# A change to a kernel

A Trainium2 kernel in raw Bass. Each change is traced through the code before it is run; then its result is given, and at the end why.

## The inputs

From the reference program:

~~~python
kernel_name = 'mk_gnn_resnorm_d1_gnn_r32_179265'
_drawn_inputs = setup_inputs
def setup_inputs(seed: int=0):
    np.random.seed(seed)
    _w = jnp.asarray
    def _rec_inputs():
        import jax
        import jax.numpy as jnp
        _gk = jax.random.key(seed)
        x = -0.0003713 + 1 * jax.random.normal(jax.random.fold_in(_gk, 1), (3125, 128), jnp.float32)
        src = jax.random.randint(jax.random.fold_in(_gk, 2), (50000,), 0, 3125, jnp.int32)
        dst = jax.random.randint(jax.random.fold_in(_gk, 3), (50000,), 0, 3125, jnp.int32)
        _o = jnp.argsort(dst, stable=True)
        src = src[_o]
        dst = dst[_o]
        return (x, src, dst)
    x, src, dst = _rec_inputs()
    def _L0_gnn_setup():
        import jax, jax.numpy as jnp
        import numpy as np
        N_NODES = 3125
        N_EDGES = 18750
        H = 128
        NUM_STEPS = 5
        key = jax.random.key(seed)
        ks = jax.random.split(key, 8)
        s = 0.05
        return {'x': jax.random.normal(ks[0], (N_NODES, H), dtype=jnp.float32), 'edge_index': jax.random.randint(ks[1], (2, N_EDGES), 0, N_NODES, dtype=jnp.int64), 'W_msg': jax.random.normal(ks[2], (H, H), dtype=jnp.float32) * s, 'b_msg': jax.random.normal(ks[3], (H,), dtype=jnp.float32) * s, 'W_ih': jax.random.normal(ks[4], (3 * H, H), dtype=jnp.float32) * s, 'W_hh': jax.random.normal(ks[5], (3 * H, H), dtype=jnp.float32) * s, 'b_ih': jax.random.normal(ks[6], (3 * H,), dtype=jnp.float32) * s, 'b_hh': jax.random.normal(ks[7], (3 * H,), dtype=jnp.float32) * s}
    _L0_gnn_all = _L0_gnn_setup()
    _L0_gnn_in = {k: v for k, v in _L0_gnn_all.items() if k in ('W_msg', 'b_msg', 'W_ih', 'W_hh', 'b_ih', 'b_hh')}
    del _L0_gnn_all
    return {'x': x, 'src': src, 'dst': dst, 'L0_gnn_W_msg': _L0_gnn_in['W_msg'], 'L0_gnn_b_msg': _L0_gnn_in['b_msg'], 'L0_gnn_W_ih': _L0_gnn_in['W_ih'], 'L0_gnn_W_hh': _L0_gnn_in['W_hh'], 'L0_gnn_b_ih': _L0_gnn_in['b_ih'], 'L0_gnn_b_hh': _L0_gnn_in['b_hh']}
def setup_inputs(seed=0):
    import zlib
    import numpy as np
    out = dict(_drawn_inputs(seed))
    spreads = {}
    factors = {}
    for name, (base, spread) in spreads.items():
        noise = np.random.default_rng([zlib.crc32(name.encode()), seed]).standard_normal(out[name].shape)
        drawn = base * np.exp(spread * noise) if base else spread * noise
        out[name] = jnp.asarray(drawn.astype(out[name].dtype))
    for name, factor in factors.items():
        out[name] = (out[name] * factor).astype(out[name].dtype)
    return out
~~~

## The kernel

This version passes the check below. Parts that the changes do not touch are left out, as marked.

~~~python
from contextlib import ExitStack
import concourse.bass as bass
from concourse import mybir
ALU = mybir.AluOpType
ACT = mybir.ActivationFunctionType
F32 = mybir.dt.float32
F32R = mybir.dt.float32r
BF16 = mybir.dt.bfloat16
F16 = mybir.dt.float16
I32 = mybir.dt.int32
U8 = mybir.dt.uint8
P = 128
H = 128
STEPS = 5
EPS = 1e-5
ROUND = 1.5 * 2.0 ** 23
GROUP = 16
RANGES = P // GROUP
PLANES = 3
WIN = 320
HALF = 64
REPEAT = 128
BANKS = 8
BANK = 512
COLS = 5
KEYS = 6
HIGH, LOW = 6, 22
DUP = 2
LEGS = 7
HOTS = 3
STAGED = 8
LATE = 4
SLOTS = 10
LINE = 32
LOG_256 = 5.545177444479562
SCALE = 32.0
MOST_SQUARES = 2.0 ** 14
MOST_X = 2.0 ** 7
MOST_MESSAGE = 65000.0
R_BANK, Z_BANK, IN_BANK, HN_BANK = 0, 1, 2, 7
AGG_BANKS = (4, 5)
MSG_BANKS = (3, 6)
COUNT_BANKS = (6, 7)
LATE_BANK = 6
W_MSG_BANK, W_BANK = 5, 3
X_BANKS = (3, 2, 3, 3, 3, 3, 3)
SLOT_BANKS = (0, 1, 2)
KEY_BANKS = (6, 7)
MSG_BANKS_FIRST = (4, 5)
ROWS_BANK, SUM_BANK = 0, 3
ROW_BANKS = (1, 7)
SOONER = 5
LOWS_FIRST, LOWS_SOONER = 2, 4
X_SOONER = 4
TILES_SOONER = 4
REST_AT, W_AT = 1, 4
SPREAD_AT, USE_AT = 7, 9
STORED_TOO = (0, 3)
GATES_AT = 6
GATES_AT_END = 4
BY_ACT = (2, 5, 8, 11)
def gnn_kernel(nc, x, src, dst, w_msg, b_msg, w_ih, w_hh, b_ih, b_hh, out):
    N = x.shape[0]
    E = src.shape[0]
    KT = -(-N // P)
    GT = P // GROUP
    TAIL = N - (KT - 1) * P
    GLAST = -(-TAIL // GROUP)
    KLAST = GLAST * GROUP
    PT = GT // 2
    FULL_PAIRS = (KT - 1) * PT
    PAIRS = KT * PT
    NP = (KT - 1) * P + KLAST
    LW = NP // LEGS
    CW = -(-NP // (PLANES * RANGES * 4)) * 4
    WORDS = RANGES * CW
    WIDE = (LEGS - 1) * LW
    DR = 125
    DW = E // DR
    UNITS = -(-KT // 2)
    PIECES = UNITS
    FB = NP // BANKS
    SIDES = 2
# ... lines 84 to 87 left out
    with ExitStack() as ctx:
        def sb(name, shape, dt):
            return ctx.enter_context(nc.sbuf_tensor(name, shape, dt))
        def sem(name):
            return ctx.enter_context(nc.semaphore(name))
        def lines(size):
            return -(-size // LINE) * LINE
        ARENA = lines(nc.sbuf_base)
        end = [0]
        def at(name, shape, dt, offset):
            size = 1 if dt == U8 else 2 if dt in (BF16, F16) else 4
            for n in shape[1:]:
                size *= n
            end[0] = max(end[0], offset + lines(size))
            return nc.alloc_sbuf_tensor_at(name, shape, dt, offset=ARENA + offset)
        class Row:
            def __init__(self, offset):
                self.offset = offset
            def next(self, name, shape, dt):
                size = 2 if dt in (BF16, F16) else 4
                for n in shape[1:]:
                    size *= n
                tensor = at(name, shape, dt, self.offset)
                self.offset += lines(size)
                return tensor
        kept = Row(0)
        A = kept.next("A", [P, KT, WORDS], I32)
# ... lines 115 to 118 left out
        AT_WORK = kept.offset
# ... lines 120 to 122 left out
        AT_HOTS = counting.offset
# ... lines 124 to 139 left out
        def work(name):
            return later.next(name, [P, LW], F32)[:, :]
# ... lines 142 to 146 left out
        AT_FIRST = apart.offset
# ... lines 148 to 176 left out
        def gen(name, n, dt=F32):
            return general.next(name, [P, n], dt)[:, :]
# ... lines 179 to 194 left out
        PS = ctx.enter_context(nc.psum_tensor("PS", [P, BANKS, BANK], F32))
# ... lines 196 to 198 left out
        ones = small[:, 8:9]
        minus = small[:, 9:10]
# ... lines 201 to 204 left out
        before = small[0:PAIRS, 17:19]
        start_f = small[0:PAIRS, 19:21]
        matched = small[0:PAIRS, 21:22]
        repeats = small[0:PAIRS, 22:24]
# ... lines 209 to 212 left out
        w_sum = small[:, 36:37]
        b_sum = small[:, 37:38]
        too_much = small[:, 38:40]
# ... lines 216 to 218 left out
        flag = small[0:1, 33:34].bitcast(I32)
        def span(flat, b):
            return flat[:, b * LW:(b + 1) * LW]
        def segments(lo, hi):
            found = []
            while lo < hi:
                a, w = divmod(lo, WORDS)
                n = min(hi - lo, WORDS - w)
                found.append((a, w, w + n, lo))
                lo += n
            return found
        def width(u):
            return min(2, KT - 2 * u)
        def tiles_of(u):
            return slice(2 * u, 2 * u + width(u))
        b_in, bmsg_in, x_in = sem("b_in"), sem("bmsg_in"), [sem(f"x_in{i}") for i in range(X_SOONER)]
        ends_in, edges_in, w_msg_in, w_in = sem("ends_in"), sem("edges_in"), sem("w_msg_in"), sem("w_in")
        tail_zeroed, zeroed, consts_made, keys_zeroed, lines_made = (
            sem(n) for n in ("tail_zeroed", "zeroed", "consts_made", "keys_zeroed", "lines_made"))
        prep_chain = sem("prep_chain")
        below_made, at_row_made, rows_counted, edges_kept, rows_picked, starts_set = (
            sem(n) for n in ("below_made", "at_row_made", "rows_counted", "edges_kept", "rows_picked", "starts_set"))
        slots_kept_too, w_msg_turned, w_msg_kept = sem("slots_kept_too"), sem("w_msg_turned"), sem("w_msg_kept")
        src_in, win_dst_in = sem("src_in"), sem("win_dst_in")
        planes_made, planes_kept, keys_kept, factors_made = (
            sem(n) for n in ("planes_made", "planes_kept", "keys_kept", "factors_made"))
        slots_made, slots_turned, slots_kept = sem("slots_made"), sem("slots_turned"), sem("slots_kept")
        distance_made, matched_made, repeats_made, matched_summed, flag_set = (
            sem(n) for n in ("distance_made", "matched_made", "repeats_made", "matched_summed", "flag_set"))
        bmsg_scaled, b_high_made, b_two_made, bounds_made, squares_made, limits_made = (
            sem(n) for n in ("bmsg_scaled", "b_high_made", "b_two_made", "bounds_made", "squares_made", "limits_made"))
        w_turned, w_kept, x_turned, x_kept = (sem(n) for n in ("w_turned", "w_kept", "x_turned", "x_kept"))
# ... lines 251 to 272 left out
        messages = nc.dram_tensor("messages", (N, H), F32, kind="Internal").ap()
        MU = -(-KT // 4)
        dst_2d = dst.rearrange("(a b) -> a b", b=DW)
        src_2d = src.rearrange("(a b) -> a b", b=DW)
        def by_tile(nodes, tiles, a, z):
            return nodes[a * P:z * P, :].rearrange("(k p) h -> p k h", p=P), tiles[:, a:z, :]
        def last_tile(nodes, tiles):
            return nodes[(KT - 1) * P:N, :], tiles[0:TAIL, KT - 1, :]
        COLS_OF = ((0, 1, 2), (2, 3, 4))
        def sides(p):
            return range(2 if p < FULL_PAIRS else 1)
        W_PARTS = (range(0, 4), range(4, 6))
        PLANE_AT, LOW_AT, HIGH_AT, KEY_AT = range(4)
        def placing(p, side):
            k, q = divmod(p, PT)
            row = side * P // 2 + q * GROUP
            return (A[row:row + GROUP, k, :].rearrange("c (r w) -> c r w", r=RANGES),
                    stage[:, p % STAGED, side % len(sides(p)), :])
        def landed(k):
            return 16 * (GT - len(STORED_TOO)) * (k // 2 + 1)
        def landed_too(k):
            return 16 * len(STORED_TOO) * (k // 2 + 1)
        SPREADS = tuple(segments(0, WIDE))
        SPREAD_FOR = tuple(max(i for i, s in enumerate(SPREADS) if s[3] < (j + 1) * LW) + 1 for j in range(LEGS - 1))
        ITEMS = tuple((k, j) for k in range(KT) for j in range(LEGS - 1))
        def items_until(p):
            return max(0, p - USE_AT) * (LEGS - 1) // PT
        CASTS = tuple((k, i) for k in range(KT) for i in range(len(SPREADS)))
        def casts_until(p):
            k, n = divmod(max(0, p - SPREAD_AT), PT)
            return len(SPREADS) * k + min(n, len(SPREADS))
        EARLY = 8
        BEFORE_GATES = 3
        IN_FIRST = {2: (0,), 4: (1, 2), 6: (3, 4)}
        AT_PIECE = {7: (10,), 8: (11,), 9: (12,)}
        AT_PIECE_FIRST = {1: (5,), 2: (6,), 3: (7,), 6: (8, 9), 7: (10,), 8: (11,), 9: (12,)}
        def leg_of(p):
            return min(p, NP - 1) // LW
        def unit_needs(u):
            return leg_of(2 * P * (u + 1) - 1) + 1
        def late_units(t):
            return range(5 if t == 1 else EARLY + 2, UNITS)
        SEQUENCE = tuple((t, b, e) for t in range(1, STEPS) for b in range(LEGS) for e in range(PIECES))
        SLOT_OF = {at_piece: n for n, at_piece in enumerate(SEQUENCE)}
        MADE, USED = {}, {}
# ... lines 318 to 329 left out
        def slot_free(at_piece):
            n = SLOT_OF[at_piece]
            return USED[SEQUENCE[n - SLOTS]] if n >= SLOTS else None
        def expansions(at_piece):
            t, b, e = at_piece
            for a, w, z, lo in segments(b * LW, (b + 1) * LW):
                o = lo - b * LW
                yield (ring[:, SLOT_OF[at_piece] % SLOTS, 0:width(e), o:o + z - w],
                       A_bytes[:, tiles_of(e), w:z, a])
        ENDS = [0] + [min((b + 1) * LW // P, KT) for b in range(LEGS - 1)] + [KT]
        QUADS = tuple(range(ENDS[b], ENDS[b + 1]) for b in range(LEGS))
        RES_DONE = tuple(ENDS[1:])
        assert all(len(q) <= 4 for q in QUADS)
        def rows(k):
            return KLAST if k == KT - 1 else P
        def messages_of(t, i):
            if t == 0:
                return PS[:, msg_bank(t, i), 0:2 * H].rearrange("p (k h) -> p k h", k=2)
            return msg32[:, (t * UNITS + i) % 2, :, :]
        def msg_bank(t, i):
            return (MSG_BANKS_FIRST if t == 0 else MSG_BANKS)[(t * UNITS + i) % 2]
        block = ctx.enter_context(nc.Block())
        @block.sync
        def _(sp):
            with nc.allow_non_contiguous_dma(reason="the last edge of each row, 125 numbers"):
                sp.dma_start(ends[0:DR, 0:1], dst_2d[:, DW - 1:DW]).then_inc(ends_in, 16)
            sp.dma_start(edges_dst[0:DR, :], dst_2d).then_inc(edges_in, 16)
            for i in range(X_SOONER - 1):
                nodes, tiles = by_tile(x, y, 4 * i, 4 * i + 4)
                sp.dma_start(tiles, nodes).then_inc(x_in[i], 16)
            for a, z in ((12, 18), (18, KT - 1)):
                nodes, tiles = by_tile(x, y, a, z)
                sp.dma_start(tiles, nodes).then_inc(x_in[-1], 16)
            sp.wait_ge(tail_zeroed, 1)
            nodes, tile = last_tile(x, y)
            sp.dma_start(tile, nodes).then_inc(x_in[-1], 16)
            sp.dma_start(w_raw[:, 0:3, :], w_ih.rearrange("(g p) h -> p g h", p=P)).then_inc(w_in, 16)
            sp.dma_start(w_raw[:, 3:6, :], w_hh.rearrange("(g p) h -> p g h", p=P)).then_inc(w_in, 16)
# ... lines 368 to 393 left out
        def _(pool):
# ... lines 395 to 440 left out
            with pool.Else():
# ... lines 442 to 444 left out
                def hold_wait(n):
                    pool.wait_ge(gs_idle, n)
                    nc.gpsimd.tensor_tensor(g_idle[:, 1:2], g_idle[:, 0:1], g_idle[:, 0:1], ALU.add).then_inc(gs_idle, 1)
                nc.gpsimd.memset(g_idle[:, 0:1], 0.0).then_inc(gs_idle, 1)
                with pool.Fori(0, STEPS) as t:
# ... lines 450 to 459 left out
        def _(pe):
            def message(t, u):
                n_before = t * UNITS + u
                if t > 0:
                    pe.wait_ge(h_ready, (t - 1) * LEGS + unit_needs(u))
                    if n_before >= UNITS + 2:
                        pe.wait_ge(msg32_ready, n_before - UNITS - 1)
                else:
                    pe.wait_ge(x_kept, u // 2 + 1)
                    if u >= 2:
                        pe.wait_ge(parts_ready, u - 1)
                    pe.matmul(PS[:, msg_bank(t, u), 0:width(u) * H], ones_two[0:2, :],
                              b_two[0:2, :].unsqueeze(1).to_broadcast([2, width(u), H]), start=True, stop=False,
                              skip_group_check=True)
                for k in range(2 * u, 2 * u + width(u)):
                    for side in range(2 if k == KT - 1 else 1):
                        n = rows(k)
                        mm = pe.matmul(PS[side * n:(side + 1) * n, msg_bank(t, u), k % 2 * H:(k % 2 + 1) * H],
                                       hT[:, k * P:k * P + n], wT[:, 6, :], start=t > 0, stop=True, skip_group_check=t == 0)
                mm.then_inc(msg_made, 1)
            def turn_nodes(i):
                if i >= 2:
                    pe.wait_ge(x_kept, i - 1 if i < X_SOONER - 1 else i)
                for k in range(4 * i, min(4 * i + 4, KT)):
                    n = rows(k)
                    mm = pe.transpose(PS[:, X_BANKS[i], (k % 4) * P:(k % 4) * P + n], y[0:n, k, :], ident[0:n, 0:n])
                mm.then_inc(x_turned, 1)
            def turn_weights(i):
                pe.wait_ge(w_in, 32)
                pe.wait_ge(x_kept, -(-KT // 4))
                if i:
                    pe.wait_ge(w_kept, i)
                for n, g in enumerate(W_PARTS[i]):
                    mm = pe.transpose(PS[:, W_BANK, n * P:(n + 1) * P], w_raw[:, g, :], ident[:, :])
                mm.then_inc(w_turned, 1)
            def turn_back(g):
                if g >= 2:
                    pe.wait_ge(y_made, g - 1)
                for n, k in enumerate(QUADS[g]):
                    mm = pe.transpose(PS[0:rows(k), MSG_BANKS[g % 2], n * P:(n + 1) * P],
                                      hT[:, k * P:k * P + rows(k)], ident[:, :])
                mm.then_inc(out_turned, 1)
            pe.wait_ge(consts_made, 1)
            pe.wait_ge(below_made, 1)
            for s in range(SIDES):
                mm = pe.matmul(PS[0:PAIRS, ROWS_BANK, s:s + 1], below[0:DR, s, 0:PAIRS], ones[0:DR, :], start=True, stop=True)
            mm.then_inc(rows_counted, 1)
            pe.wait_ge(edges_kept, 1)
            pe.wait_ge(at_row_made, 1)
# ... lines 509 to 514 left out
            for i in range(2):
                pe.wait_ge(x_in[i], 16)
                turn_nodes(i)
                if i == 0:
# ... lines 519 to 522 left out
            for i, slots in enumerate((plane, low, high, key)):
# ... lines 524 to 527 left out
                for bank, c in (tuple((SLOT_BANKS[i], c) for c in range(COLS)) if i < KEY_AT else
                                tuple((KEY_BANKS[side], c) for side in range(SIDES) for c in COLS_OF[side])):
                    edges = slots[0:PAIRS, :, :].rearrange("p s w -> p (s w)")[:, c * P:(c + 1) * P]
                    mm = pe.transpose(PS[:, bank, c * PAIRS:(c + 1) * PAIRS], edges, ident[0:PAIRS, 0:PAIRS])
                mm.then_inc(slots_turned, 1)
                if i == PLANE_AT:
                    pe.wait_ge(x_in[2], 16)
                    turn_nodes(2)
                if i == LOW_AT:
                    pe.wait_ge(x_in[-1], 48)
                    turn_nodes(X_SOONER - 1)
            for u in range(LOWS_SOONER, SOONER):
                message(0, u)
            pe.wait_ge(x_kept, X_SOONER)
            pe.wait_ge(matched_made, 1)
            pe.wait_ge(repeats_made, 1)
            pe.wait_ge(limits_made, 1)
            for i in range(2):
                pe.matmul(PS[0:1, SUM_BANK, 0:1], too_much[:, i:i + 1], minus, start=(i == 0), stop=False)
            pe.matmul(PS[0:1, SUM_BANK, 0:1], matched, ones[0:PAIRS, :], start=False, stop=False)
            for s in range(SIDES):
                mm = pe.matmul(PS[0:1, SUM_BANK, 0:1], repeats[:, s:s + 1], minus[0:PAIRS, :], start=False, stop=(s == 1))
            mm.then_inc(matched_summed, 1)
            pe.wait_ge(flag_set, 1)
            fast = pe.value_load(flag, min_val=0, max_val=1)
            with pe.If(fast == 1):
                def count(p):
                    if p >= 2:
                        pe.wait_ge(count_kept, p - 1)
                    pe.wait_ge(hots_ready, p + 1)
                    for side in sides(p):
                        for n, c in enumerate(COLS_OF[side]):
                            mm = pe.matmul(PS[:, COUNT_BANKS[p % 2], side * CW:(side + 1) * CW],
                                           hot_key[:, p % HOTS, :, 3 * side + n], hot_row[:, p % HOTS, c, :],
                                           start=(n == 0), stop=(n == 2))
                    mm.then_inc(counted, 1)
                def both_parts(k, bank, moving):
                    last = 1 if k == KT - 1 else 2
                    for part in range(last):
                        mm = pe.matmul(PS[:, bank, 0:LW], parts[:, k, part, :], moving, start=(k == 0 and part == 0),
                                       stop=(k == KT - 1), skip_group_check=True)
                    return mm
                def wide(k, j):
                    if j == 0:
                        pe.wait_ge(parts_ready, k // 2 + 1)
                    if (k, MSG_BANKS_FIRST[0]) == (0, j):
                        pe.wait_ge(parts_ready, UNITS)
                    pe.wait_ge(spread_made, k * len(SPREADS) + SPREAD_FOR[j])
                    return both_parts(k, j, spread[:, k % 2, j * LW:(j + 1) * LW])
                def last_leg(k):
                    pe.wait_ge(late_made, k + 1)
                    return both_parts(k, LATE_BANK, late[:, k % LATE, :])
# ... lines 580 to 633 left out
                def product(t, b, e):
                    at_piece = (t, b, e)
                    pe.wait_ge(*MADE[at_piece])
                    for k in range(2 * e, 2 * e + width(e)):
                        last = 1 if k == KT - 1 else 2
                        for part in range(last):
                            mm = pe.matmul(PS[:, AGG_BANKS[(t * LEGS + b) % 2], 0:LW], parts[:, k, part, :],
                                           ring[:, SLOT_OF[at_piece] % SLOTS, k % 2, :],
                                           start=(k == 0 and part == 0), stop=(k == KT - 1))
                    mm.then_inc(USED[at_piece][0], 1)
# ... lines 644 to 673 left out
            with pe.Else():
# ... lines 675 to 681 left out
                with pe.Fori(0, STEPS) as t:
# ... lines 683 to 700 left out
                    for r in range(BANKS):
                        mm = pe.matmul(PS[:, r, 0:FB], g_zero, g_iota[:, 0:FB], start=False, stop=True,
                                       skip_group_check=True)
                    mm.then_inc(gs_summed, 1)
                    pe.wait_ge(gs_agg_kept, t + 1)
                    for b in range(BANKS):
# ... lines 707 to 717 left out
        def _(act):
# ... lines 719 to 721 left out
            act.dma_start(bmsg[:, :], bass.AP(tensor=b_msg.tensor, offset=b_msg.offset,
                                              ap=[[0, P], [1, H]])).then_inc(bmsg_in, 16)
            with nc.allow_non_contiguous_dma(reason="biases to partitions, 384 numbers each"):
                act.dma_start(bih, b_ih.rearrange("(g p) -> p g", p=P)).then_inc(b_in, 16)
                act.dma_start(bhh, b_hh.rearrange("(g p) -> p g", p=P)).then_inc(b_in, 16)
            act.wait_ge(bmsg_in, 16)
            nc.scalar.activation(bmsg[:, :], bmsg[:, :], ACT.Copy, scale=SCALE).then_inc(bmsg_scaled, 1)
            act.wait_ge(edges_in, 16)
            nc.scalar.activation(edges_dst_r[0:DR, :], edges_dst[0:DR, :], ACT.Copy).then_inc(edges_kept, 1)
            act.wait_ge(bmsg_scaled, 1)
            nc.scalar.activation(b_two[0:2, :], bmsg[0:2, :], ACT.Copy).then_inc(b_high_made, 1)
            act.wait_ge(w_msg_turned, 1)
            nc.scalar.activation(wT[:, 6, :], PS[:, W_MSG_BANK, 0:P], ACT.Copy, scale=SCALE).then_inc(w_msg_kept, 1)
            nc.scalar.activation(squared[:, 0, :], w_raw[:, 6, :], ACT.Abs, accum_out=w_sum)
            act.wait_ge(bmsg_scaled, 1)
            nc.scalar.activation(squared[:, 1, :], bmsg[:, :], ACT.Abs, accum_out=b_sum).then_inc(bounds_made, 1)
            def sum_squares(i):
                a, z = ((0, 8), (8, 17), (17, KT))[i]
                for n in ((0, 1), (2, 3), ())[i]:
                    act.wait_ge(x_in[n], 48 if n == X_SOONER - 1 else 16)
                nc.scalar.activation(squared[:, 2 + a:2 + z, :], y[:, a:z, :], ACT.Square,
                                     accum_out=squares[:, i:i + 1]).then_inc(squares_made, 1)
            def keep_weights(i):
                g, n = W_PARTS[i][0], len(W_PARTS[i])
                act.wait_ge(w_turned, i + 1)
                nc.scalar.activation(wT[:, g:g + n, :], PS[:, W_BANK, 0:n * P].rearrange("p (g h) -> p g h", g=n),
                                     ACT.Copy).then_inc(w_kept, 1)
            def keep_nodes(i):
                lo, hi = 4 * i * P, min(4 * (i + 1) * P, NP)
                act.wait_ge(x_turned, i + 1)
                nc.scalar.activation(hT[:, lo:hi], PS[:, X_BANKS[i], 0:hi - lo], ACT.Copy).then_inc(x_kept, 1)
            def high_part(t, u):
                if t == 0:
                    act.wait_ge(msg_made, u + 1)
                else:
                    act.wait_ge(msg32_ready, (t - 1) * UNITS + u + 1)
                if width(u) == 2:
                    nc.scalar.activation(parts[:, 2 * u:2 * u + 2, 0, :], messages_of(t, u), ACT.Copy).then_inc(high_ready, 1)
                else:
                    nc.scalar.activation(parts[0:KLAST, KT - 1, 0, :], messages_of(t, u)[0:KLAST, 0, :], ACT.Copy)
                    nc.scalar.activation(parts[KLAST:P, KT - 1, 1, :], messages_of(t, u)[KLAST:P, 0, :],
                                         ACT.Copy).then_inc(high_ready, 1)
            def deviation(groups):
                for g in groups:
                    a, z = QUADS[g][0], QUADS[g][-1] + 1
                    act.wait_ge(quad_made, g + 1)
                    if z == KT:
                        nc.scalar.activation(std[0:KLAST, z - 1, 0:1], mv[0:KLAST, z - 1, 1:2], ACT.Sqrt, bias=eps[0:KLAST, :])
                        z -= 1
                    nc.scalar.activation(std[:, a:z, 0], mv[:, a:z, 1], ACT.Sqrt, bias=eps).then_inc(std_made, 1)
            keep_nodes(0)
            sum_squares(0)
            for u in range(2):
                high_part(0, u)
            keep_nodes(1)
            act.wait_ge(planes_made, 1)
            nc.scalar.activation(plane[0:PAIRS, :, :], whole_plane[0:PAIRS, :, :], ACT.Copy).then_inc(planes_kept, 1)
            for u in range(2, LOWS_SOONER):
                high_part(0, u)
            sum_squares(1)
            def turned(bank):
                return PS[:, bank, 0:COLS * PAIRS].rearrange("p (c n) -> p n c", c=COLS)
            def keep_slots(i, pairs, kept):
                to = (valT, lowT, highT)[i][:, :, :].rearrange("p (n c) d -> p n c d", c=COLS)[:, pairs, :, :]
                data = turned(SLOT_BANKS[i])[:, pairs, :].unsqueeze(3).to_broadcast([P, len(range(PAIRS)[pairs]), COLS, DUP])
                nc.scalar.activation(to, data, *((ACT.Exp, 0.0, LOG_256) if i == PLANE_AT else (ACT.Copy,))).then_inc(kept, 1)
            pairs_sooner, pairs_rest = slice(0, TILES_SOONER * PT), slice(TILES_SOONER * PT, PAIRS)
            act.wait_ge(slots_turned, PLANE_AT + 1)
            keep_slots(PLANE_AT, pairs_sooner, slots_kept)
            keep_nodes(2)
            sum_squares(2)
            act.wait_ge(slots_turned, LOW_AT + 1)
            keep_slots(LOW_AT, pairs_sooner, slots_kept)
            keep_nodes(X_SOONER - 1)
            act.wait_ge(consts_made, 3)
            act.wait_ge(slots_made, KEY_AT)
            nc.scalar.activation(apart_key[0:PAIRS, :, :], key[0:PAIRS, :, :], ACT.Abs, bias=key_mid[0:PAIRS, :]).then_inc(distance_made, 1)
            act.wait_ge(slots_turned, HIGH_AT + 1)
            keep_slots(HIGH_AT, pairs_sooner, slots_kept)
            act.wait_ge(distance_made, 1)
            nc.scalar.activation(apart_key[0:PAIRS, :, :], apart_key[0:PAIRS, :, :], ACT.Sign, scale=-1.0, bias=key_far[0:PAIRS, :],
                                 accum_out=matched).then_inc(matched_made, 1)
            act.wait_ge(keys_zeroed, 1)
            act.wait_ge(slots_turned, KEY_AT + 1)
            nc.scalar.activation(keyT[:, :, 0:2], turned(KEY_BANKS[0])[:, :, 0:2], ACT.Copy)
            nc.scalar.activation(keyT[0:HALF, :, 2], turned(KEY_BANKS[0])[0:HALF, :, 2], ACT.Copy).then_inc(slots_kept, 1)
            for u in range(LOWS_SOONER, SOONER):
                high_part(0, u)
            act.wait_ge(flag_set, 1)
            fast = act.value_load(flag, min_val=0, max_val=1)
            with act.If(fast == 1):
                def keep_count(p):
                    k, q = divmod(p, PT)
                    if k >= 2 and q == 0:
                        act.wait_ge(stored[k % 2], landed(k - 2))
                        act.wait_ge(stored_too[k % 2], landed_too(k - 2))
                    act.wait_ge(counted, p + 1)
                    n = len(sides(p))
                    nc.scalar.activation(stage[:, p % STAGED, 0:n, :],
                                         PS[:, COUNT_BANKS[p % 2], 0:n * CW].rearrange("p (s w) -> p s w", s=n),
                                         ACT.Copy).then_inc(count_kept, 1)
                def spread_bytes(k, i):
                    a, w, z, lo = SPREADS[i]
                    if i == 0:
                        act.wait_ge(stored[k % 2], landed(k))
                        act.wait_ge(stored_too[k % 2], landed_too(k))
                        if k >= 2:
                            act.wait_ge(spread_used, (LEGS - 1) * (k - 1))
                    nc.scalar.activation(spread[:, k % 2, lo:lo + z - w], A_bytes[:, k, w:z, a], ACT.Copy).then_inc(spread_made, 1)
# ... lines 831 to 844 left out
                for bank in (0, 2, 3, 5):
                    act.wait_ge(first_made, bank + 1)
                    nc.scalar.activation(first[:, bank * LW:(bank + 1) * LW], PS[:, bank, 0:LW], ACT.Copy, scale=1.0 / SCALE).then_inc(kept_by_act, 1)
                def keep_agg(t, b):
                    done = (t - 1) * LEGS + b
                    act.wait_ge(agg_made, done + 1)
                    if b >= 2 or t >= 2:
                        act.wait_ge(n_made, done + LEGS - 1)
                    nc.scalar.activation(agg[b % 2], PS[:, AGG_BANKS[(t * LEGS + b) % 2], 0:LW], ACT.Copy,
                                         scale=1.0 / SCALE).then_inc(agg_kept, 1)
                def sigmoids(t, b):
                    done = t * LEGS + b
                    act.wait_ge(rz_made, done + 1)
                    if done:
                        act.wait_ge(n_half, done)
                    nc.scalar.activation(gate_r, PS[:, R_BANK, 0:LW], ACT.Sigmoid, bias=brz[:, 0:1])
                    if done >= 2:
                        act.wait_ge(zd_made, done - 1)
                    nc.scalar.activation(gate_z[done % 2], PS[:, Z_BANK, 0:LW], ACT.Sigmoid, bias=brz[:, 1:2]).then_inc(rz_ready, 1)
                def candidate(t, b):
                    done = t * LEGS + b
                    act.wait_ge(pre_ready, done + 1)
                    if done:
                        act.wait_ge(h_ready, done)
                    nc.scalar.activation(cand, pre_n, ACT.Tanh, bias=bih[:, 2:3]).then_inc(cand_ready, 1)
                def expand(t, b, e):
                    at_piece = (t, b, e)
                    if slot_free(at_piece):
                        act.wait_ge(*slot_free(at_piece))
                    for to, data in expansions(at_piece):
                        last = nc.scalar.activation(to, data, ACT.Copy)
                    last.then_inc(made_by_act, 1)
# ... lines 877 to 949 left out
        def _(dve):
            order = [0]
            def link(ins):
                order[0] += 1
                ins.then_inc(prep_chain, 1)
                dve.wait_ge(prep_chain, order[0])
            def message(t, u):
                w = width(u)
                n_before = t * UNITS + u
                dve.wait_ge(msg_made, n_before + 1)
                if n_before >= UNITS + 2:
                    dve.wait_ge(parts_ready, n_before - 1)
                nc.vector.tensor_tensor(messages_of(t, u)[:, 0:w, :],
                                        PS[:, msg_bank(t, u), 0:w * H].rearrange("p (k h) -> p k h", k=w),
                                        bmsg[:, :].unsqueeze(1).to_broadcast([P, w, H]),
                                        ALU.add).then_inc(msg32_ready, 1)
            def low_part(t, u):
                dve.wait_ge(high_ready, t * UNITS + u + 1)
                if width(u) == 2:
                    nc.vector.tensor_tensor(parts[:, 2 * u:2 * u + 2, 1, :], messages_of(t, u),
                                            parts[:, 2 * u:2 * u + 2, 0, :], ALU.subtract).then_inc(parts_ready, 1)
                else:
                    nc.vector.tensor_tensor(parts[KLAST:P, KT - 1, 0, :], messages_of(t, u)[KLAST:P, 0, :],
                                            parts[KLAST:P, KT - 1, 1, :], ALU.subtract).then_inc(parts_ready, 1)
            def both(t, units):
                for u in units:
                    if u == units[0]:
                        message(t, u)
                    if u < units[-1]:
                        message(t, u + 1)
                    low_part(t, u)
# ... lines 981 to 998 left out
            def norm(groups):
                for g in groups:
# ... lines 1001 to 1007 left out
                    for k in QUADS[g]:
                        n = rows(k)
                        nc.vector.tensor_scalar(y[0:n, k, :], y[0:n, k, :], mv[0:n, k, 0:1], rstd[0:n, k, 0:1],
                                                ALU.subtract, ALU.mult).then_inc(res_made, 1)
            nc.vector.memset(ends[0:1, 1:2], -1)
            dve.wait_ge(consts_made, 1)
# ... lines 1014 to 1018 left out
            link(nc.vector.tensor_copy(ends_f, ends[0:DR, :]))
            nc.vector.tensor_scalar(below[0:DR, :, :], thr_row[0:DR, :, :], ends_f[:, 0:1], None, ALU.is_gt).then_inc(below_made, 1)
            dve.wait_ge(below_made, 1)
            nc.vector.scalar_tensor_tensor(out=at_row[0:DR, :, :], in0=thr_row[0:DR, :, :], scalar=ends_f[:, 1:2],
                                           in1=below[0:DR, :, :], op0=ALU.is_gt, op1=ALU.subtract).then_inc(at_row_made, 1)
            dve.wait_ge(consts_made, 2)
            dve.wait_ge(b_high_made, 1)
            link(nc.vector.tensor_tensor(b_rest[0:2, :], bmsg[0:2, :], b_two[0:2, :], ALU.subtract))
            link(nc.vector.tensor_scalar(b_rest[0:2, :], b_rest[0:2, :], ident[0:2, 1:2], None, ALU.mult))
            nc.vector.scalar_tensor_tensor(out=b_two[0:2, :], in0=b_two[0:2, :], scalar=ident[0:2, 0:1], in1=b_rest[0:2, :],
                                           op0=ALU.mult, op1=ALU.add).then_inc(b_two_made, 1)
            dve.wait_ge(rows_counted, 1)
            for s in range(SIDES):
                dve.wait_ge(rows_picked, s + 1)
                link(nc.vector.tensor_scalar(before_too[0:PAIRS, :], PS[0:PAIRS, ROW_BANKS[s], 0:DW], thr[:, s:s + 1], 0.0,
                                             ALU.is_lt, ALU.add, accum_out=before[:, s:s + 1]))
                link(nc.vector.scalar_tensor_tensor(out=start_f[:, s:s + 1], in0=PS[0:PAIRS, ROWS_BANK, s:s + 1], scalar=float(DW),
                                                    in1=before[:, s:s + 1], op0=ALU.mult, op1=ALU.add))
                nc.vector.tensor_scalar(start_i[:, s:s + 1], start_f[:, s:s + 1], float(E - WIN), None, ALU.min).then_inc(starts_set, 1)
            for u in range(LOWS_FIRST):
                low_part(0, u)
            nodes, groups_dst = win_src[0:PAIRS, :, :], win_dst[0:PAIRS, :, :]
            planes, words, all_lines, ranges, keys = (t[0:PAIRS, :, :] for t in (whole_plane, word, line, rng, key))
            dve.wait_ge(src_in, 32)
            nc.vector.tensor_scalar(planes, nodes, -(WORDS - 1) / 2, 1.0 / WORDS, ALU.add, ALU.mult).then_inc(planes_made, 1)
            dve.wait_ge(planes_made, 1)
            link(nc.vector.scalar_tensor_tensor(out=words, in0=planes, scalar=-float(WORDS), in1=nodes, op0=ALU.mult, op1=ALU.add))
            link(nc.vector.tensor_scalar(all_lines, words, -(LOW - 1) / 2, 1.0 / LOW, ALU.add, ALU.mult))
            nc.vector.scalar_tensor_tensor(out=low[0:PAIRS, :, :], in0=all_lines, scalar=-float(LOW), in1=words,
                                           op0=ALU.mult, op1=ALU.add).then_inc(slots_made, 1)
            link(nc.vector.tensor_scalar(ranges, all_lines, -(HIGH - 1) / 2, 1.0 / HIGH, ALU.add, ALU.mult))
            nc.vector.scalar_tensor_tensor(out=high[0:PAIRS, :, :], in0=ranges, scalar=-float(HIGH), in1=all_lines,
                                           op0=ALU.mult, op1=ALU.add).then_inc(slots_made, 1)
            dve.wait_ge(win_dst_in, 32)
            for s in range(SIDES):
                link(nc.vector.tensor_scalar(key[0:PAIRS, s, :], win_dst[0:PAIRS, s, :], thr[:, s:s + 1], float(RANGES),
                                             ALU.subtract, ALU.mult))
            nc.vector.scalar_tensor_tensor(out=keys, in0=ranges, scalar=1.0, in1=keys,
                                           op0=ALU.add, op1=ALU.add).then_inc(slots_made, 1)
            dve.wait_ge(bounds_made, 1)
            link(nc.vector.scalar_tensor_tensor(out=too_much[:, 1:2], in0=w_sum, scalar=MOST_X * SCALE, in1=b_sum,
                                                op0=ALU.mult, op1=ALU.add))
            link(nc.vector.tensor_scalar(too_much[:, 1:2], too_much[:, 1:2], MOST_MESSAGE, None, ALU.is_gt))
            dve.wait_ge(squares_made, 3)
            for i in range(1, 3):
                link(nc.vector.tensor_tensor(squares[:, 0:1], squares[:, 0:1], squares[:, i:i + 1], ALU.add))
            nc.vector.tensor_scalar(too_much[:, 0:1], squares[:, 0:1], MOST_SQUARES, None, ALU.is_gt).then_inc(limits_made, 1)
            for s in range(SIDES):
                last = nc.vector.scalar_tensor_tensor(out=word[0:PAIRS, s, 0:WIN - REPEAT], in0=win_dst[0:PAIRS, s, REPEAT:WIN],
                                                      scalar=0.0, in1=win_dst[0:PAIRS, s, 0:WIN - REPEAT], op0=ALU.add,
                                                      op1=ALU.is_equal, accum_out=repeats[:, s:s + 1])
            last.then_inc(repeats_made, 1)
            for u in range(LOWS_FIRST, LOWS_SOONER):
                low_part(0, u)
            def pairs_of(k):
                return slice(k * PT * COLS, (k + 1) * PT * COLS)
            def high_and_low(k):
                nc.vector.tensor_tensor(hot_high[:, k % 2, :, :, :],
                                        iota_high.unsqueeze(1).to_broadcast([P, PT * COLS, HIGH, DUP]),
                                        highT[:, pairs_of(k), :].unsqueeze(2).to_broadcast([P, PT * COLS, HIGH, DUP]),
                                        ALU.is_equal).then_inc(factors_made, 1)
                nc.vector.tensor_tensor(hot_low[:, k % 2, :, :].rearrange("p n (b d) -> p n b d", d=DUP),
                                        iota_low.rearrange("p (b d) -> p b d", d=DUP).unsqueeze(1).to_broadcast([P, PT * COLS, LOW // DUP, DUP]),
                                        lowT[:, pairs_of(k), :].unsqueeze(2).to_broadcast([P, PT * COLS, LOW // DUP, DUP]),
                                        ALU.is_equal).then_inc(factors_made, 1)
            def high_times_value(k):
                dve.wait_ge(factors_made, 3 * k + 1)
                nc.vector.tensor_tensor(hot_high[:, k % 2, :, :, :], hot_high[:, k % 2, :, :, :],
                                        valT[:, pairs_of(k), :].unsqueeze(2).to_broadcast([P, PT * COLS, HIGH, DUP]),
                                        ALU.mult).then_inc(factors_made, 1)
            dve.wait_ge(b_in, 32)
            nc.vector.tensor_tensor(brz, bih[:, 0:2], bhh[:, 0:2], ALU.add)
            dve.wait_ge(keys_zeroed, 1)
            dve.wait_ge(slots_turned, KEY_AT + 1)
            turned = PS[:, KEY_BANKS[1], 0:COLS * PAIRS].rearrange("p (c n) -> p n c", c=COLS)
            nc.vector.tensor_copy(keyT[:, :, 4:6], turned[:, :, 3:5])
            nc.vector.tensor_copy(keyT[HALF:P, :, 3], turned[HALF:P, :, 2]).then_inc(keys_kept, 1)
            dve.wait_ge(lines_made, 1)
            dve.wait_ge(slots_kept, HIGH_AT + 1)
            high_and_low(0)
            high_times_value(0)
            dve.wait_ge(matched_summed, 1)
            nc.vector.tensor_scalar(flag, PS[0:1, SUM_BANK, 0:1], float(2 * E - PAIRS * SIDES * WIN), None,
                                    ALU.is_equal).then_inc(flag_set, 1)
            dve.wait_ge(slots_kept, KEY_AT + 1)
            dve.wait_ge(keys_kept, 1)
            dve.wait_ge(flag_set, 1)
            fast = dve.value_load(flag, min_val=0, max_val=1)
            with dve.If(fast == 1):
                def one_hots(p):
# ... lines 1109 to 1118 left out
                    nc.vector.tensor_tensor(
                        hot_row[:, p % HOTS, 0:n, :].rearrange("p c (a b d) -> p c a b d", a=HIGH, d=DUP),
                        highs.unsqueeze(3).to_broadcast([P, n, HIGH, LOW // DUP, DUP]),
                        lows.unsqueeze(2).to_broadcast([P, n, HIGH, LOW // DUP, DUP]), ALU.mult).then_inc(hots_ready, 1)
                    if (k + 1, q) == (TILES_SOONER, HOTS - 1):
                        dve.wait_ge(slots_kept_too, 3)
# ... lines 1125 to 1143 left out
                def before_tanh(t, b):
                    done = t * LEGS + b
                    dve.wait_ge(n_made, done + 1)
                    dve.wait_ge(rz_ready, done + 1)
                    if done:
                        dve.wait_ge(h_ready, done)
                    nc.vector.scalar_tensor_tensor(out=pre_n, in0=PS[:, HN_BANK, 0:LW], scalar=bhh[:, 2:3], in1=gate_r,
                                                   op0=ALU.add, op1=ALU.mult).then_inc(n_half, 1)
                    dve.wait_ge(n_half, done + 1)
                    nc.vector.tensor_tensor(pre_n, PS[:, IN_BANK, 0:LW], pre_n, ALU.add).then_inc(pre_ready, 1)
                def less_cand(t, b):
                    dve.wait_ge(cand_ready, t * LEGS + b + 1)
                    nc.vector.tensor_tensor(diff, span(hT[:, :], b), cand, ALU.subtract).then_inc(d_made, 1)
                def times_z(t, b):
                    done = t * LEGS + b
                    dve.wait_ge(d_made, done + 1)
                    nc.vector.tensor_tensor(diff, gate_z[done % 2], diff, ALU.mult).then_inc(zd_made, 1)
                def new_h(t, b):
                    dve.wait_ge(zd_made, t * LEGS + b + 1)
                    nc.vector.tensor_tensor(span(hT[:, :], b), cand, diff, ALU.add).then_inc(h_ready, 1)
                def after_tanh(t, b):
                    less_cand(t, b)
                    times_z(t, b)
                    new_h(t, b)
# ... lines 1168 to 1253 left out
_INS = ['x', 'src', 'dst', 'L0_gnn_W_msg', 'L0_gnn_b_msg', 'L0_gnn_W_ih', 'L0_gnn_W_hh', 'L0_gnn_b_ih', 'L0_gnn_b_hh']
def kernel(**inputs):
# ... lines 1256 to 1261 left out
    for name in _INS:
        a = _np.ascontiguousarray(inputs[name])
        arrays[f"in_{name}"] = a
        args.append(nc.dram_tensor(f"in_{name}", a.shape, _mybir.dt.from_np(a.dtype), kind="ExternalInput").ap())
    args.append(nc.dram_tensor("out", inputs['x'].shape, _mybir.dt.float32, kind="ExternalOutput").ap())
# ... lines 1267 to 1270 left out
~~~

## The check

Each version is built for the chip and then run in the instruction-level simulator with its race detector on. The run must end, and the outputs must be finite and agree with the reference within bounds. A version can fail by a data race, a semaphore race, a deadlock, NaN or inf, wrong values, a read of memory that it has not written, or a refusal by the build. The simulator fills memory that was never written with NaN and refuses most reads of bytes that still belong to an earlier tile. The race detector takes semaphore waits and drains, with what follows from them, as order. Queue order serves between TensorE's matmuls and transposes, except in the row-tile case below; on another engine it does not order a compute instruction's write after an earlier compute instruction's read, whatever the distance. It also counts as data races, when nothing orders them, two engines on one PSUM bank and 32-partition quadrant, reads included; two matmuls from different row tiles of one tiling mode into one bank and quadrant; and two Pool instructions in which different Q7 cores both read or both write the same 16 partitions, the cores being counted from each operand's start partition. A wait on an engine's compute instruction covers its earlier compute instructions. Most reads of SBUF or PSUM bytes last written under another tensor's name are refused, padding included.

## Change 1, to the kernel above

~~~diff
--- before.py
+++ after.py
@@ -43,15 +43,15 @@
 COUNT_BANKS = (6, 7)
 LATE_BANK = 6
 W_MSG_BANK, W_BANK = 5, 3
-X_BANKS = (3, 2, 3, 3, 3, 3, 3)
+X_BANKS = (3, 2, 3, 3, 3, 6, 3)
 SLOT_BANKS = (0, 1, 2)
 KEY_BANKS = (6, 7)
 MSG_BANKS_FIRST = (4, 5)
-ROWS_BANK, SUM_BANK = 0, 3
+ROWS_BANK, SUM_BANK, SUM_AT = 0, 0, 511
 ROW_BANKS = (1, 7)
-SOONER = 5
-LOWS_FIRST, LOWS_SOONER = 2, 4
-X_SOONER = 4
+SOONER = 4
+LOWS_SOONER = 2
+X_SOONER = 6
 TILES_SOONER = 4
 REST_AT, W_AT = 1, 4
 SPREAD_AT, USE_AT = 7, 9
@@ -231,7 +231,7 @@
             return min(2, KT - 2 * u)
         def tiles_of(u):
             return slice(2 * u, 2 * u + width(u))
-        b_in, bmsg_in, x_in = sem("b_in"), sem("bmsg_in"), [sem(f"x_in{i}") for i in range(X_SOONER)]
+        b_in, bmsg_in, x_in = sem("b_in"), sem("bmsg_in"), [sem(f"x_in{i}") for i in range(4)]
         ends_in, edges_in, w_msg_in, w_in = sem("ends_in"), sem("edges_in"), sem("w_msg_in"), sem("w_in")
         tail_zeroed, zeroed, consts_made, keys_zeroed, lines_made = (
             sem(n) for n in ("tail_zeroed", "zeroed", "consts_made", "keys_zeroed", "lines_made"))
@@ -354,7 +354,7 @@
             with nc.allow_non_contiguous_dma(reason="the last edge of each row, 125 numbers"):
                 sp.dma_start(ends[0:DR, 0:1], dst_2d[:, DW - 1:DW]).then_inc(ends_in, 16)
             sp.dma_start(edges_dst[0:DR, :], dst_2d).then_inc(edges_in, 16)
-            for i in range(X_SOONER - 1):
+            for i in range(3):
                 nodes, tiles = by_tile(x, y, 4 * i, 4 * i + 4)
                 sp.dma_start(tiles, nodes).then_inc(x_in[i], 16)
             for a, z in ((12, 18), (18, KT - 1)):
@@ -479,7 +479,7 @@
                 mm.then_inc(msg_made, 1)
             def turn_nodes(i):
                 if i >= 2:
-                    pe.wait_ge(x_kept, i - 1 if i < X_SOONER - 1 else i)
+                    pe.wait_ge(x_kept, i - 1 if i == 2 else i)
                 for k in range(4 * i, min(4 * i + 4, KT)):
                     n = rows(k)
                     mm = pe.transpose(PS[:, X_BANKS[i], (k % 4) * P:(k % 4) * P + n], y[0:n, k, :], ident[0:n, 0:n])
@@ -535,19 +535,19 @@
                     turn_nodes(2)
                 if i == LOW_AT:
                     pe.wait_ge(x_in[-1], 48)
-                    turn_nodes(X_SOONER - 1)
-            for u in range(LOWS_SOONER, SOONER):
-                message(0, u)
-            pe.wait_ge(x_kept, X_SOONER)
+                    turn_nodes(3)
             pe.wait_ge(matched_made, 1)
             pe.wait_ge(repeats_made, 1)
             pe.wait_ge(limits_made, 1)
             for i in range(2):
-                pe.matmul(PS[0:1, SUM_BANK, 0:1], too_much[:, i:i + 1], minus, start=(i == 0), stop=False)
-            pe.matmul(PS[0:1, SUM_BANK, 0:1], matched, ones[0:PAIRS, :], start=False, stop=False)
+                pe.matmul(PS[0:1, SUM_BANK, SUM_AT:SUM_AT + 1], too_much[:, i:i + 1], minus, start=(i == 0), stop=False)
+            pe.matmul(PS[0:1, SUM_BANK, SUM_AT:SUM_AT + 1], matched, ones[0:PAIRS, :], start=False, stop=False)
             for s in range(SIDES):
-                mm = pe.matmul(PS[0:1, SUM_BANK, 0:1], repeats[:, s:s + 1], minus[0:PAIRS, :], start=False, stop=(s == 1))
+                mm = pe.matmul(PS[0:1, SUM_BANK, SUM_AT:SUM_AT + 1], repeats[:, s:s + 1], minus[0:PAIRS, :], start=False, stop=(s == 1))
             mm.then_inc(matched_summed, 1)
+            turn_nodes(4)
+            pe.wait_ge(slots_kept, KEY_AT + 1)
+            turn_nodes(5)
             pe.wait_ge(flag_set, 1)
             fast = pe.value_load(flag, min_val=0, max_val=1)
             with pe.If(fast == 1):
@@ -738,7 +738,7 @@
             def sum_squares(i):
                 a, z = ((0, 8), (8, 17), (17, KT))[i]
                 for n in ((0, 1), (2, 3), ())[i]:
-                    act.wait_ge(x_in[n], 48 if n == X_SOONER - 1 else 16)
+                    act.wait_ge(x_in[n], 48 if n == 3 else 16)
                 nc.scalar.activation(squared[:, 2 + a:2 + z, :], y[:, a:z, :], ACT.Square,
                                      accum_out=squares[:, i:i + 1]).then_inc(squares_made, 1)
             def keep_weights(i):
@@ -776,7 +776,7 @@
             keep_nodes(1)
             act.wait_ge(planes_made, 1)
             nc.scalar.activation(plane[0:PAIRS, :, :], whole_plane[0:PAIRS, :, :], ACT.Copy).then_inc(planes_kept, 1)
-            for u in range(2, LOWS_SOONER):
+            for u in range(LOWS_SOONER, SOONER):
                 high_part(0, u)
             sum_squares(1)
             def turned(bank):
@@ -792,7 +792,6 @@
             sum_squares(2)
             act.wait_ge(slots_turned, LOW_AT + 1)
             keep_slots(LOW_AT, pairs_sooner, slots_kept)
-            keep_nodes(X_SOONER - 1)
             act.wait_ge(consts_made, 3)
             act.wait_ge(slots_made, KEY_AT)
             nc.scalar.activation(apart_key[0:PAIRS, :, :], key[0:PAIRS, :, :], ACT.Abs, bias=key_mid[0:PAIRS, :]).then_inc(distance_made, 1)
@@ -805,8 +804,8 @@
             act.wait_ge(slots_turned, KEY_AT + 1)
             nc.scalar.activation(keyT[:, :, 0:2], turned(KEY_BANKS[0])[:, :, 0:2], ACT.Copy)
             nc.scalar.activation(keyT[0:HALF, :, 2], turned(KEY_BANKS[0])[0:HALF, :, 2], ACT.Copy).then_inc(slots_kept, 1)
-            for u in range(LOWS_SOONER, SOONER):
-                high_part(0, u)
+            for i in range(3, X_SOONER):
+                keep_nodes(i)
             act.wait_ge(flag_set, 1)
             fast = act.value_load(flag, min_val=0, max_val=1)
             with act.If(fast == 1):
@@ -1035,8 +1034,12 @@
                 link(nc.vector.scalar_tensor_tensor(out=start_f[:, s:s + 1], in0=PS[0:PAIRS, ROWS_BANK, s:s + 1], scalar=float(DW),
                                                     in1=before[:, s:s + 1], op0=ALU.mult, op1=ALU.add))
                 nc.vector.tensor_scalar(start_i[:, s:s + 1], start_f[:, s:s + 1], float(E - WIN), None, ALU.min).then_inc(starts_set, 1)
-            for u in range(LOWS_FIRST):
+            for u in range(LOWS_SOONER):
                 low_part(0, u)
+            dve.wait_ge(bounds_made, 1)
+            link(nc.vector.scalar_tensor_tensor(out=too_much[:, 1:2], in0=w_sum, scalar=MOST_X * SCALE, in1=b_sum,
+                                                op0=ALU.mult, op1=ALU.add))
+            link(nc.vector.tensor_scalar(too_much[:, 1:2], too_much[:, 1:2], MOST_MESSAGE, None, ALU.is_gt))
             nodes, groups_dst = win_src[0:PAIRS, :, :], win_dst[0:PAIRS, :, :]
             planes, words, all_lines, ranges, keys = (t[0:PAIRS, :, :] for t in (whole_plane, word, line, rng, key))
             dve.wait_ge(src_in, 32)
@@ -1055,10 +1058,6 @@
                                              ALU.subtract, ALU.mult))
             nc.vector.scalar_tensor_tensor(out=keys, in0=ranges, scalar=1.0, in1=keys,
                                            op0=ALU.add, op1=ALU.add).then_inc(slots_made, 1)
-            dve.wait_ge(bounds_made, 1)
-            link(nc.vector.scalar_tensor_tensor(out=too_much[:, 1:2], in0=w_sum, scalar=MOST_X * SCALE, in1=b_sum,
-                                                op0=ALU.mult, op1=ALU.add))
-            link(nc.vector.tensor_scalar(too_much[:, 1:2], too_much[:, 1:2], MOST_MESSAGE, None, ALU.is_gt))
             dve.wait_ge(squares_made, 3)
             for i in range(1, 3):
                 link(nc.vector.tensor_tensor(squares[:, 0:1], squares[:, 0:1], squares[:, i:i + 1], ALU.add))
@@ -1068,8 +1067,6 @@
                                                       scalar=0.0, in1=win_dst[0:PAIRS, s, 0:WIN - REPEAT], op0=ALU.add,
                                                       op1=ALU.is_equal, accum_out=repeats[:, s:s + 1])
             last.then_inc(repeats_made, 1)
-            for u in range(LOWS_FIRST, LOWS_SOONER):
-                low_part(0, u)
             def pairs_of(k):
                 return slice(k * PT * COLS, (k + 1) * PT * COLS)
             def high_and_low(k):
@@ -1098,7 +1095,7 @@
             high_and_low(0)
             high_times_value(0)
             dve.wait_ge(matched_summed, 1)
-            nc.vector.tensor_scalar(flag, PS[0:1, SUM_BANK, 0:1], float(2 * E - PAIRS * SIDES * WIN), None,
+            nc.vector.tensor_scalar(flag, PS[0:1, SUM_BANK, SUM_AT:SUM_AT + 1], float(2 * E - PAIRS * SIDES * WIN), None,
                                     ALU.is_equal).then_inc(flag_set, 1)
             dve.wait_ge(slots_kept, KEY_AT + 1)
             dve.wait_ge(keys_kept, 1)
~~~

### Trace

1. Hunks in order.
 - Constants: `X_BANKS[5]` 3→6; `SUM_BANK` 3→0 with `SUM_AT` = 511; `SOONER` 5→4; `LOWS_FIRST` dropped; `LOWS_SOONER` 4→2; `X_SOONER` 4→6.
 - `x_in` becomes a literal four semaphores; SP loop becomes literal 3.
 - `turn_nodes` wait: `i - 1 if i == 2 else i`.
 - PE: printed messages loop and `pe.wait_ge(x_kept, X_SOONER)` removed; sum moved to bank 0 column 511; `turn_nodes(4)`, a wait on `slots_kept` 4 and `turn_nodes(5)` added.
 - ACT: `sum_squares` literal 3; `high_part` range becomes 2..3; `keep_nodes(3)` moved after the keys, with 4 and 5 added; late `high_part` removed.
 - DVE: lows 0 and 1 only; the `too_much[:, 1:2]` pair moved up; flag read moved to bank 0 column 511.

2. Sizes. N = 3125 gives KT = 25, TAIL = 53, KLAST = 64, PT = 4, PAIRS = 100, NP = 3136, LW = 448, UNITS = 13. CW = ceil(3136/96)*4 = 132, so a two-sided count fills columns 0..263 of its bank.

3. Input semaphores. SP loads groups 0..2 into `x_in[0..2]` (16 each), and the 12–18, 18–24 and tail loads raise `x_in[-1]`, which is `x_in[3]`, to 48. `sum_squares(1)` waits on `x_in[3]` at 48 through `48 if n == 3`. PE waits 48 before `turn_nodes(3)`, which also covers the reads by turns 4 and 5. These counts agree.

4. Does the sum in bank 0 destroy the plane transposes? They fill columns 0..499 (COLS*PAIRS = 500), and column 511 is outside. By the Trainium skill's PSUM page `first_mm` clears bits of the bank and quadrant, not data, and nothing accumulates onto the transposes. The five matmuls form one group, with only `i == 0` starting; the next PE writes, turns 4 and 5, go to banks 3 and 6.

5. Can bank 0 collide there? ACT reads it in `keep_slots(PLANE_AT, pairs_sooner, ...)`, which is earlier on ACT than `matched_made`; PE waits for `matched_made`, so that read is covered. DVE reads `PS[0:1, SUM_BANK, SUM_AT:SUM_AT + 1]` after `matched_summed`. ACT's reading of the remaining pairs is not printed; whatever ACT does inside its `If` follows `act.wait_ge(flag_set, 1)`, which follows the DVE read. DVE's old `ROWS_BANK` reads precede `starts_set` and the source loads behind the planes. Bank 0 holds up.

6. Moved DVE pair. `bounds_made` comes from ACT after the two `Abs` activations, before `keep_nodes(0)`, and depends on no later DVE work. Both instructions use `link`, so the in-place compare is ordered; `limits_made` later covers column 1. No new wait cycle comes from this.

7. Low parts. With `LOWS_SOONER` = 2, DVE gives `parts_ready` 2 before the branch. `message(0, 2)` needs 1 and `message(0, 3)` needs 2, which is enough for the two banks 4 and 5. ACT's `high_part(0, 2)` and `(0, 3)` need `msg_made` 3 and 4. The PE calls for units 2 and 3 are in left-out lines (519 to 522 or 524 to 527): in the earlier version the printed loop was only unit 4, so the hidden lines issued 0..3. If they name a changed constant, the count would change; this cannot be settled from the print. Unit 4 moves to hidden loops as well.

8. Turns and keeps, by hand. Turn 2 needs `x_kept` 1, turn 3 needs 3, turn 4 needs 4, turn 5 needs 5. ACT gives 3 at `keep_nodes(2)`, before the low slots, so turn 3 passes. ACT then handles keys and `keep_nodes(3)` (x_kept 4) without needing the flag; PE has finished the sum and does turn 4 in bank 3; ACT keeps it (5); PE does turn 5 in bank 6; ACT keeps it (6). No cycle among these.

9. Bank 3: turn 4 writes it after `x_kept` 4, so `keep_nodes(3)` has read it. Bank 6 before turn 5: ACT reads key bank 6 up to `keyT[0:HALF, :, 2]`, whose increment is the fourth of `slots_kept`; `pe.wait_ge(slots_kept, KEY_AT + 1)` waits for it. DVE reads bank 7 only. The write side of turn 5 is ordered.

10. Who reuses bank 6 after turn 5? Question: is ACT's read in `keep_nodes(5)`, `PS[:, X_BANKS[i], 0:hi - lo]` with columns 0..511 of bank 6, ordered before the next PE write there? The next printed writer is `count(0)`: `PS[:, COUNT_BANKS[p % 2], side * CW:(side + 1) * CW]`, bank 6, columns 0..263, on all partitions. For p = 0 the guard `if p >= 2` is skipped, leaving only `pe.wait_ge(hots_ready, p + 1)`, plus the earlier `flag_set`.

11. Chain for `hots_ready` 1. DVE reaches `one_hots(0)` after `slots_kept` 4, `keys_kept` and `flag_set`. ACT's fourth `slots_kept` precedes `keep_nodes(3)`, so it says nothing about `keep_nodes(5)`. `flag_set` comes from DVE after `matched_summed`, which PE raises before turns 4 and 5. Neither carries `x_kept` 6. The head of `one_hots` is partly left out; the printed parts work with `hot_high`, `hot_low` and `hot_row`, none of which needs `hT`.

12. What could order it on PE? The deleted line `pe.wait_ge(x_kept, X_SOONER)` would have meant 6 now, and it is gone. Turn 5 itself waits only for 5. `turn_nodes(6)` would wait for `x_kept` 6, but its call is in left-out lines of the branch; that it comes after pair 0 is an inference. A unit-4 message needs only `x_kept` 3. The second guard, `count_kept` at p = 2, is too late for p = 0.

13. Consequence. `count(0)` can start while ACT is still reading the same words of bank 6. That is a write after a read across engines on overlapping bytes, and also a same-bank, same-quadrant access by two engines, which the Trainium skill's PSUM page names as a collision. In the earlier version bank 6's last reader before `count(0)` was the key copy, ordered through `slots_kept` 4 and DVE. The new reader lies outside that chain.

14. Other places. `count(1)` uses bank 7, last read by DVE's key copies before `hots_ready`, so it is ordered. `count(2)` on bank 6 waits `count_kept` 1, an ACT increment that follows `keep_nodes(5)` in ACT's code. Turn 6 uses bank 3 behind `x_kept` 6. Only p = 0 is exposed.

15. Weighing. The bank 6 read by `keep_nodes(5)` against `count(0)` has no printed order, and a detector that between engines takes only semaphore waits and drains, with what follows from them, as order would report it. A hidden wait on `x_kept` 6 before the first count would save the version. Hidden message calls tied to `LOWS_SOONER` would hang it earlier, but no printed line shows that. The forecast is a data race on PSUM bank 6.

Verdict before the run: it fails with a data race (chance of passing: 27 in 100).

### Result

The version failed with a data race.

~~~text
PsumBankConflict: PSUM bank conflict (core 0): Activation READ(PS) and the earlier PE WRITE(PS) both use PSUM bank 6, partitions 0-31, and nothing orders them: the earlier instruction is PE instruction #69 and engine Activation is only synchronized with PE instructions through #67.
Prior Instruction I-1299 :  PE Matmult out=[dt.float32@PS_set+3072:[[4096, 128], [1, 132]]] in=[dt.bfloat16@hot_row_58_set+132:[[1980, 128], [1, 132]], dt.bfloat16@hot_key_57_set+1:[[2304, 128], [6, 128]]] start_tensor_calc=False stop_tensor_calc=False tile_size=(128, 128) tile_position=(0, 0) 
Current Instruction I-5348 : ACT Activation wait:S[x_turned]>=6 out=[dt.float32@hT_set+2560:[[3136, 128], [1, 512]]] in=[dt.float32@PS_set+3072:[[4096, 128], [1, 512]], 0, 1, 0] func=ActivationFunctionType.Copy  update:S[x_kept]++1
~~~

## Trying a fix

Steps 10 to 13 found this: the Activation read waiting on `x_turned` 6 is `keep_nodes(5)`, and PE #69, writing 132 columns of bank 6, belongs to `count(0)`. PE needs `x_kept` 6 before its branch, the deleted wait's place relative to the counts; both branches are then covered.

~~~diff
--- before.py
+++ after.py
@@ -549,4 +549,5 @@
             pe.wait_ge(slots_kept, KEY_AT + 1)
             turn_nodes(5)
+            pe.wait_ge(x_kept, X_SOONER)
             pe.wait_ge(flag_set, 1)
             fast = pe.value_load(flag, min_val=0, max_val=1)
~~~

The sixth `x_kept` increment is attached to the bank 6 read of `keep_nodes(5)`, so `count(0)` now follows that read. ACT reaches it without `flag_set` or a count, and PE has already raised `x_turned` 6 and `matched_summed`, so the wait closes no cycle. The remaining risk lies in the left-out branch code, whose turns, messages and low parts must match the new constants. Chance of passing: 85 in 100.

The patched version passed the check.

The run confirms that the wait on `x_kept` 6 orders `count(0)` behind `keep_nodes(5)` and that it closes no wait cycle; the patched version was not run on a chip. It cures the fault and keeps turns 4 and 5 before the branch. It gives up any overlap of `keep_nodes(5)` with PE's flag load; the overlap with `count(0)` was the fault itself. Placed just before the first count, the wait would serve that count but not `pe.Else()`. Whether that branch needs it rests on left-out lines.

## Why change 1 failed

The rule is that two engines on one PSUM bank and quadrant need an order between them; the message states it, and the Trainium skill's PSUM page calls two engines there at once a collision. Before the change group 5 used bank 3, and the last reader of bank 6 before `count(0)` was the key copy, ordered by `slots_kept` 4. By the code a chip could copy count data into `hT`; that page reports wrong reads on collision.

The trace in hindsight. The forecast was right. Steps 10 to 13 decided it, by looking for `x_kept` 6 on every path to `count(0)`. Step 13 pictured the write after the read; the simulator met the same missing order with the matmul first.

The failing run closes step 12's doubt: no hidden wait on `x_kept` 6 precedes `count(0)`. The patched version keeps the constants of step 7 and passes, so the hidden message calls do not hang. Steps 5, 7, 11 and 12 leaned partly on left-out lines, and step 12 on a guess.

To carry over. When a transpose's PSUM bank is moved to one that a later stage reuses, look for a wait that carries the new evacuation's own increment, or that of a later compute instruction of the same engine, to the bank's next writer, first trip included; a signal raised earlier by the same engine does not cover it.
